# A change to a kernel

A Trainium2 kernel in raw Bass. Each change is traced through the code before it is run; then its result is given, and at the end why.

## The inputs

From the reference program:

~~~python
kernel_name = 'mk_seq_postln_d4_jaxref_r8_ac17f0'
~~~

The reference program's inputs, by name, type and shape:

~~~text
L0_attn_x: float32 [8, 256, 128]
L0_attn_ig_w: float32 [8, 16, 16]
L0_attn_ig_b: float32 [8, 16]
L0_attn_ag_w: float32 [8, 16, 16]
L0_attn_ag_b: float32 [8, 16]
L0_attn_a_param: float32 [128]
L0_ffn_wqkv: float32 [2, 128, 1536]
L0_ffn_q_scale: float32 [2, 64]
L0_ffn_k_scale: float32 [2, 64]
L0_ffn_wo: float32 [2, 512, 128]
L0_ffn_ln_g: float32 [2, 128]
L0_ffn_ln_b: float32 [2, 128]
L0_ffn_w1: float32 [2, 128, 682]
L0_ffn_b1: float32 [2, 682]
L0_ffn_w2: float32 [2, 341, 128]
L0_ffn_b2: float32 [2, 128]
L1_attn_W_in: float32 [128, 512]
L1_attn_conv_w: float32 [256, 1, 4]
L1_attn_conv_b: float32 [256]
L1_attn_W_xproj: float32 [256, 33]
L1_attn_w_dt: float32 [256]
L1_attn_b_dt: float32 [256]
L1_attn_A_log: float32 [256, 16]
L1_attn_D_param: float32 [256]
L1_attn_W_out: float32 [256, 128]
L1_ffn_w_router: float32 [128, 32]
L1_ffn_w_gate: float32 [32, 128, 128]
L1_ffn_w_up: float32 [32, 128, 128]
L1_ffn_w_down: float32 [32, 128, 128]
L2_attn_la_wqs: float32 [16, 128, 64]
L2_attn_la_wks: float32 [16, 128, 64]
L2_attn_la_wvs: float32 [16, 128, 64]
L2_attn_la_pw: float32 [1024, 128]
L2_attn_la_pb: float32 [128]
L2_attn_la_g: float32 [128]
L2_attn_la_b: float32 [128]
L2_attn_lf_w1: float32 [128, 512]
L2_attn_lf_b1: float32 [512]
L2_attn_lf_w2: float32 [512, 128]
L2_attn_lf_b2: float32 [128]
L2_attn_lf_g: float32 [128]
L2_attn_lf_b: float32 [128]
L2_attn_sa_wqs: float32 [16, 128, 64]
L2_attn_sa_wks: float32 [16, 128, 64]
L2_attn_sa_wvs: float32 [16, 128, 64]
L2_attn_sa_pw: float32 [1024, 128]
L2_attn_sa_pb: float32 [128]
L2_attn_sa_g: float32 [128]
L2_attn_sa_b: float32 [128]
L2_attn_pf_w1: float32 [128, 512]
L2_attn_pf_b1: float32 [512]
L2_attn_pf_w2: float32 [512, 128]
L2_attn_pf_b2: float32 [128]
L2_attn_pf_g: float32 [128]
L2_attn_pf_b: float32 [128]
L2_ffn_router_w: float32 [8, 128]
L2_ffn_rg: float32 [8, 128, 512]
L2_ffn_ru: float32 [8, 128, 512]
L2_ffn_rd: float32 [8, 512, 128]
L2_ffn_sg: float32 [128, 1024]
L2_ffn_su: float32 [128, 1024]
L2_ffn_sd: float32 [1024, 128]
L3_attn_w_qkv: float32 [128, 384]
L3_attn_w_o: float32 [128, 128]
L3_attn_log_xi: float32 [16]
L3_ffn_weight: float32 [128, 128]
L3_ffn_alpha: float32 [1]
L3_ffn_bias: float32 [128]
~~~

## The kernel

This version passes the check below. Parts that the changes do not touch are left out, as marked.

~~~python
from collections import namedtuple
from contextlib import ExitStack
import numpy as np
import concourse.bass as bass
from concourse import mybir
F32 = mybir.dt.float32
I32 = mybir.dt.int32
BF16 = mybir.dt.bfloat16
ALU = mybir.AluOpType
ACT = mybir.ActivationFunctionType
AX = mybir.AxisListType
P = 128
B, L, D = 8, 256, 128
T = B * L
NT = T // P
TPB = L // P
# ... lines 17 to 24 left out
DIN, NS, NCONV = 2 * D, 16, 4
XP = 2 * NS + 1
E1, C1 = 32, (5 * T + 4 * 32 - 1) // (4 * 32)
E2, C2, IR, IS = 8, 5 * T // (4 * 8), 4 * D, 8 * D
# ... lines 29 to 35 left out
        self.sem, self.per = sem, per
    def at(self, i, c):
        return i * self.per + c + 1
# ... lines 39 to 45 left out
    for k, (sem, word) in enumerate(zip(pool, spec.split(), strict=False)):
# ... lines 47 to 54 left out
def tables():
# ... lines 56 to 69 left out
    by_key = lambda ok: np.concatenate([np.where(ok.T, f(0), f(NEG))[0:P], np.where(ok.T, f(0), f(NEG))[P:, P:]], 1)
# ... lines 71 to 77 left out
    out["pos"] = t.reshape(TPB, P).T
# ... lines 79 to 87 left out
    at, off = {}, 0
    for n, a in tables().items():
        at[n] = (off, a.shape[1])
# ... lines 91 to 93 left out
def norm_dve(dve, s, n, i, y, turned=True):
    norm_stats(dve, s, n, i, y)
    norm_apply(dve, s, n, i, y, turned)
# ... lines 97 to 100 left out
        last = dve.bn_stats(n.st[:, t, :], y[:, t, :])
# ... lines 102 to 106 left out
        last = dve.bn_aggr(n.mv[:, t, :], n.st[:, t, :])
    last.then_inc(s.agg.sem, 1)
def norm_apply(dve, s, n, i, y, turned=True):
    dve.wait_ge(s.rstd.sem, s.rstd.at(i, 1))
    if turned:
# ... lines 112 to 115 left out
        last = dve.tensor_scalar(n.xn[:, t, :], y[:, t, :], n.mv[:, t, 0:1], n.rstd[:, t:t + 1],
                                 ALU.subtract, ALU.mult)
# ... lines 118 to 134 left out
        last = pe.transpose(psT[:, t * P:(t + 1) * P], n.xn[:, t, :], n.ident)
# ... lines 136 to 140 left out
def norm_buffers(ctx, nc, net, keep=False, in_psum=True):
    sb = lambda name, shape: ctx.enter_context(nc.sbuf_tensor(net.name(name), shape, F32))
# ... lines 143 to 155 left out
def stage_recurrence(nc, net, io):
    G, W2 = 4, 2 * L
    with ExitStack() as ctx:
        sb = lambda name, shape: ctx.enter_context(nc.sbuf_tensor(net.name(name), shape, F32))
        gx, ga, a2, cs, p, ip = (sb(k, [P, T]) for k in ("gx", "ga", "decay2", "log_sum", "prefix", "inverse"))
# ... lines 161 to 166 left out
        sem = lambda name: ctx.enter_context(nc.semaphore(net.name(name)))
        ident_in, rest_in, weights_in, bias_in, par_in = (sem(k) for k in ("ident_in", "rest_in", "weights_in", "bias_in", "par_in"))
        x_in = [sem(f"x_in{g}") for g in range(G)]
        s = open_stage(nc, net.pool, "zero:1 in16:1 const:1 x_ps:4 xT_in:4 ga_ps:4 gx_ps:4 gate_a:4 gate_x:4 soft:3 scale:5 block:2 "
                       "log_sum:8 bounded:4 xg:4 decay2:4 prefix:4 inverse:4 less:4 weighed:4 root:4 scaled:4 summed:8 h:4 "
                       "y_ps:4 stats:4 agg:4 dev:4 rstd:4 shift:4 xn:4 xn_ps:4 x_out:4")
        bank, ident = net.bank, net.tab("ident")
# ... lines 174 to 180 left out
        with nc.Block() as block:
            @block.sync
            def _(sp):
# ... lines 184 to 189 left out
                with nc.allow_non_contiguous_dma(reason="a few hundred biases, one to a partition"):
# ... lines 191 to 199 left out
            def _(pool):
# ... lines 201 to 206 left out
                for g in range(G):
                    pool.wait_ge(s.root.sem, s.root.at(0, g + 1))
                    pool.wait_ge(s.weighed.sem, s.weighed.at(0, g + 1))
                    pool.tensor_tensor(gx[:, cols(g)], gx[:, cols(g)], a2[:, cols(g)], ALU.mult).then_inc(s.scaled.sem, 1)
# ... lines 211 to 263 left out
            def _(act):
                with nc.allow_non_contiguous_dma(reason="biases, one to a partition"):
# ... lines 266 to 325 left out
            def _(dve):
# ... lines 327 to 338 left out
                dve.memset(run[:, :], 1.0).then_inc(s.summed.sem, 1)
# ... lines 340 to 351 left out
                dve.wait_ge(s.summed.sem, s.summed.at(0, 1))
# ... lines 353 to 368 left out
                def combine(g):
                    dve.wait_ge(s.scaled.sem, s.scaled.at(0, g + 1))
                    for b in (2 * g, 2 * g + 1):
                        dve.tensor_tensor_scan(ga[:, seq(b)], run[:, 0:L], gx[:, seq(b)], 0.0, ALU.mult, ALU.add).then_inc(s.summed.sem, 1)
                    dve.wait_ge(s.prefix.sem, s.prefix.at(0, g + 1))
                    dve.wait_ge(s.summed.sem, s.summed.at(0, 2 * g + 3))
# ... lines 375 to 405 left out
def stage_local_attention(nc, net, io, l, src, dst):
    with ExitStack() as ctx:
        sb = lambda name, shape: ctx.enter_context(nc.sbuf_tensor(net.name(name), shape, F32))
# ... lines 409 to 425 left out
        s = open_stage(nc, net.pool, "settled:0 clear:1 tables:2 h_built:1 qk_ps:4 squared:4 sums:4 clipped:4 inv_norm:4 cosd:4 sind:4 added:4 roped:4 "
                       "turned:4 qk16:4 qkT:4 v_ps:2 v_ready:2 v_mid:32 scored:4 maxed:4 top16:1 top_parts:1 top_ps:1 top_row:1 shifted:4 exped:4 "
                       "mixed:4 row_inv:4 o_ready:4 oT_ps:2 oT_ready:2 y_ready:1 x_updated:1")
        bank, ident = [b[:, :] for b in net.bank], net.tab("ident")
# ... lines 430 to 450 left out
        with nc.Block() as block:
# ... lines 452 to 464 left out
            def _(pool):
# ... lines 466 to 471 left out
                def rotate(i, p, t, follows=True):
                    if follows:
                        pool.wait_ge(s.turned.sem, s.turned.at(i - 2, 2 * t + 2))
                    for m in (2 * t, 2 * t + 1):
                        pool.wait_ge(s.sind.sem, s.sind.at(i, m + 1))
                        pool.tensor_tensor(rot[:, p, m, :], rc[:, m % 2, :], rs[:, m % 2, :], ALU.add).then_inc(s.added.sem, 1)
                    flat = lambda ap: ap[:, 2 * t:2 * t + 2, :].rearrange("p m h -> p (m h)")
                    pool.wait_ge(s.sums.sem, s.sums.at(i, 2 * t + 2))
                    settle(pool, s)
                    pool.tensor_scalar(flat(ss), flat(ss), 1e-24, None, ALU.max).then_inc(s.clipped.sem, 2)
                    pool.wait_ge(s.clipped.sem, s.clipped.at(i, 2 * t + 2))
                    pool.tensor_tensor(flat(rn), flat(ss), net.neghalf[:, 0:2 * LH], ALU.pow).then_inc(s.inv_norm.sem, 2)
                    pool.wait_ge(s.inv_norm.sem, s.inv_norm.at(i, 2 * t + 2))
                    for m in (2 * t, 2 * t + 1):
                        pool.wait_ge(s.added.sem, s.added.at(i, m + 1))
# ... lines 487 to 493 left out
                for m in range(4):
                    first_norms(m)
                    if m == 1:
                        for k in range(2):
                            pool.wait_ge(s.added.sem, s.added.at(0, k + 1))
# ... lines 499 to 508 left out
            def _(pe):
# ... lines 510 to 519 left out
                def turn(i, p, m, to=X):
# ... lines 521 to 523 left out
                    last.then_inc(s.turned.sem, 1)
# ... lines 525 to 658 left out
            def _(act):
# ... lines 660 to 668 left out
                def copy_qk16(i, m, of=X):
                    act.wait_ge(s.turned.sem, s.turned.at(i, m + 1))
# ... lines 671 to 741 left out
            def _(dve):
# ... lines 743 to 745 left out
                def rotate(i, m, bank_of=X):
                    t, j = m // 2, m % 2
                    dve.wait_ge(s.squared.sem, s.squared.at(i, m + 1))
                    dve.wait_ge(s.added.sem, s.added.at(i, max(0, m - 1)))
# ... lines 750 to 798 left out
                def add_parts(m):
                    dve.wait_ge(s.sind.sem, s.sind.at(0, m + 1))
                    dve.tensor_tensor(rot[:, 0, m, :], rc[:, m % 2, :], rs[:, m % 2, :], ALU.add).then_inc(s.added.sem, 1)
                def scale(m):
                    dve.wait_ge(s.added.sem, s.added.at(0, m + 1))
# ... lines 804 to 831 left out
def stage_gated_mlp(nc, net, io, l, x, final):
    with ExitStack() as ctx:
        sb = lambda name, shape: ctx.enter_context(nc.sbuf_tensor(net.name(name), shape, F32))
        C = len(HCH)
        hT, hn, xn, z, both = sb("hT", [P, L]), sb("hn", [P, 2, L]), sb("xn", [P, TPB, D]), sb("z", [P, L]), sb("both", [P, 2, L])
# ... lines 837 to 841 left out
        s = open_stage(nc, net.pool, f"h_clear:1 h_built:{B} h_ps:{B} ag_ps:{B * C} gelu:{B * C} u_ready:{B * C} mlp_ps:{B} both:{B} summed:{B} z_ps:{B} "
                       + prefixed("own_", STEPS) + prefixed("end_", STEPS))
        s_own, s_end = part(s, "own_"), part(s, "end_")
        ident, sm = net.tab("ident"), net.small
# ... lines 846 to 853 left out
        with nc.Block() as block:
            @block.gpsimd
            def _(pool):
# ... lines 857 to 863 left out
                def add_both(b):
                    if b >= 2:
                        pool.wait_ge(s.summed.sem, s.summed.at(0, b - 1))
                    pool.tensor_tensor(both[:, b % 2, :], x[:, cols(b)], net.xT[:, cols(b)], ALU.add).then_inc(s.both.sem, 1)
# ... lines 868 to 911 left out
            def _(pe):
# ... lines 913 to 933 left out
                def down(b):
                    pe.wait_ge(s.u_ready.sem, s.u_ready.at(0, C * (b + 1)))
                    pe.wait_ge(s.summed.sem, s.summed.at(0, b))
# ... lines 937 to 939 left out
                def turn_z(b):
                    pe.wait_ge(s.summed.sem, s.summed.at(0, b + 1))
# ... lines 942 to 966 left out
            def _(dve):
# ... lines 968 to 989 left out
                def add(b):
                    dve.wait_ge(s.mlp_ps.sem, s.mlp_ps.at(0, b + 1))
                    if final:
                        dve.wait_ge(s.both.sem, s.both.at(0, b + 1))
                        dve.wait_ge(s.z_ps.sem, s.z_ps.at(0, b))
                    dst, old = (z[:, :], both[:, b % 2, :]) if final else (x[:, cols(b)], x[:, cols(b)])
                    dve.scalar_tensor_tensor(dst, out_bank[:, 0:L], sm("b2", l), old, ALU.add, ALU.add).then_inc(s.summed.sem, 1)
# ... lines 997 to 1019 left out
        sb = lambda name, shape: ctx.enter_context(nc.sbuf_tensor(net.name(name), shape, F32))
# ... lines 1021 to 1065 left out
                        pad(i + 1)
                    conv(i)
            @block.vector
            def _(dve):
                dve.wait_ge(net.ld_w, net.w_ready)
                for i in range(B):
                    at = 2 * (NCONV - 1) * i
                    for j in range(1, NCONV):
                        for c in range(2):
                            if j == 1:
                                dve.wait_ge(s.first.sem, s.first.at(0, 2 * i + c + 1))
                            else:
                                dve.wait_ge(s.taps.sem, s.taps.at(0, at + 2 * (j - 2) + c + 1))
                            dve.scalar_tensor_tensor(acc[:, i % 2, c, :], xp[:, i % 2, c, j:j + L], net.conv_w[:, c, j:j + 1], acc[:, i % 2, c, :], ALU.mult, ALU.add)\
                                .then_inc(s.taps.sem, 1)
    close_stage(nc, net.pool)
def stage_scan(nc, net, io, xc, sz):
    with ExitStack() as ctx:
        sb = lambda name, shape: ctx.enter_context(nc.sbuf_tensor(net.name(name), shape, F32))
# ... lines 1085 to 1098 stand in the diff
        sem = lambda name: ctx.enter_context(nc.semaphore(net.name(name)))
# ... lines 1100 to 1106 stand in the diff
        both = lambda ap: ap.unsqueeze(1).to_broadcast([P, 2, L])
        dA = [bank[k][:, :].rearrange("p (c t) -> p c t", c=2) for k in range(RD)]
        c_bank, turn_bank, y_bank = bank[3], bank[4], bank[7]
        sum_bank = lambda i: bank[5 + i % 2]
        ssm_bank = lambda g: bank[6] if g == 0 else y_bank
# ... lines 1112 to 1118 stand in the diff
        tiles = lambda i: range(TPB * i, TPB * (i + 1))
        with nc.Block() as block:
            @block.sync
            def _(sp):
                def rows_out(g):
                    sp.wait_ge(s.ssm.sem, s.ssm.at(0, g + 1))
                    sp.dma_start(b_dram[:, group_of(g)], ssm[1:1 + NS, group_of(g)]).then_inc(b_out[g], 16)
                rows_out(0)
                for q in range(CHUNKS):
                    i, k = q * CH // NS, q * CH % NS
                    if q in (4, 6, 8):
                        rows_out(q // 2 - 1)
                    if q % (2 * NS // CH) == 0:
                        sp.wait_ge(b_out[i // 2], 16)
                    if q >= 4:
                        sp.wait_ge(s.inject.sem, s.inject.at(0, CH * (q - 3)))
                    sp.dma_start(b_all[:, q % 4, :, :], b_dram[k:k + CH, i * L:(i + 1) * L].partition_broadcast(P)).then_inc(b_in[q % 4], 16)
            @block.gpsimd
            def _(pool):
                def inject(n):
                    q = n // CH
                    if n % NS == 0:
                        pool.wait_ge(s.dx.sem, s.dx.at(0, n // NS + 1))
                    if n % CH == 0:
                        pool.wait_ge(b_in[q % 4], 16 * (q // 4 + 1))
                    if n >= R:
                        pool.wait_ge(s.state.sem, s.state.at(0, n - R + 1))
                    pool.tensor_tensor(dB[:, n % R, :, :], dx[:, :, seq(n)], both(b_all[:, q % 4, n % CH, :]), ALU.mult).then_inc(s.inject.sem, 1)
                def rstd_of(i):
                    of = slice(TPB * i, TPB * (i + 1))
                    pool.wait_ge(s.agg.sem, s.agg.at(0, i + 1))
# ... lines 1150 to 1157 stand in the diff
            @block.tensor
            def _(pe):
                pe.wait_ge(net.ld_w, net.w_ready)
                def project_in(g):
                    if g >= 1:
                        pe.wait_ge(s.ssm.sem, s.ssm.at(0, g))
                    if g >= 3:
                        pe.wait_ge(s.top.sem, s.top.at(0, 2 * g))
                        pe.wait_ge(s.abs.sem, s.abs.at(0, 2 * g))
                    for c in range(2):
                        last = pe.matmul(ssm_bank(g)[0:XP, :], net.w_xproj[:, c, :], xc[:, c, group_of(g)], start=(c == 0), stop=(c == 1))
                    last.then_inc(s.ssm_ps.sem, 1)
                def step_size(g, c):
                    pe.wait_ge(s.ssm.sem, s.ssm.at(0, g + 1))
                    if g >= 2 and c == 1:
                        pe.wait_ge(s.top.sem, s.top.at(0, 2 * g + 1))
                        pe.wait_ge(s.abs.sem, s.abs.at(0, 2 * g + 1))
                    pe.matmul(dt_bank(g, c)[:, :], net.w_dt[:, c * P:(c + 1) * P], ssm[0:1, group_of(g)], start=True, stop=True).then_inc(s.dt_ps.sem, 1)
                def columns(of, to):
                    for j, t in enumerate(range(of.start, of.stop)):
                        last = pe.matmul(to[:, j * NS:(j + 1) * NS], ssm[:, tok(t)], ident[0:XP, 1 + NS:XP], start=True, stop=True)
                    last.then_inc(s.cc_ps.sem, 1)
                project_in(0)
                for c in range(2):
                    step_size(0, c)
                columns(early, bank[2])
                project_in(1)
                for c in range(2):
# ... lines 1186 to 1192 stand in the diff
                    for t in range(TPB):
                        for c in range(2):
# ... lines 1195 to 1208 stand in the diff
                        if k == 0 and i >= 2:
                            pe.wait_ge(s.y2.sem, s.y2.at(0, i - 1))
                        for t in range(TPB):
                            for c in range(2):
# ... lines 1213 to 1220 stand in the diff
                            pe.matmul(sum_bank(i)[:, c * L:(c + 1) * L], skip_w[:, c, :], xc[:, c, seq(n)], start=False, stop=False)
                def project(i):
                    pe.wait_ge(s.y2.sem, s.y2.at(0, i + 1))
                    if i == 0:
                        pe.wait_ge(s.c_cols.sem, s.c_cols.at(0, 2))
                    else:
                        pe.wait_ge(s.x_out.sem, s.x_out.at(0, i))
                    for t in range(TPB):
                        for c in range(2):
                            pe.matmul(y_bank[:, tok(t)], y2[:, c, tok(t)], net.w_out[:, c, :], start=(c == 0), stop=False)
                        last = pe.matmul(y_bank[:, tok(t)], net.xT[:, i * L + t * P:i * L + (t + 1) * P], ident, start=False, stop=True)
                    last.then_inc(s.y_ps.sem, 1)
                def turn_back(i):
                    pe.wait_ge(s.xn.sem, s.xn.at(0, i + 1))
                    for t in range(TPB):
                        last = pe.transpose(y_bank[:, L + t * P:L + (t + 1) * P], net.x_tok[:, i * L + t * P:i * L + (t + 1) * P], ident)
                    last.then_inc(s.xn_ps.sem, 1)
                for n in range(LAST + LAG):
                    i, k = n // NS, n % NS
                    if 1 <= n <= LAST and by_token(n - 1):
                        turn(n - 1)
                    if n < LAST and not by_token(n):
                        c_row(n)
                    if n >= LAG:
                        add(n - LAG)
                    if n in LATE:
                        what, g, c = LATE[n]
                        if what == "in":
                            project_in(g)
                        else:
                            step_size(g, c)
                    if n == 14:
# ... lines 1253 to 1259 stand in the diff
                project(B - 1)
                turn_back(B - 1)
            @block.scalar
            def _(act):
                act.wait_ge(net.ld_w, net.w_ready)
                def keep(g):
                    act.wait_ge(s.ssm_ps.sem, s.ssm_ps.at(0, g + 1))
                    act.activation(ssm[:, group_of(g)], ssm_bank(g)[0:XP, :], ACT.Copy).then_inc(s.ssm.sem, 1)
                def magnitude(g, c):
                    act.wait_ge(s.dt_ps.sem, s.dt_ps.at(0, 2 * g + c + 1))
                    act.activation(delta[:, c, group_of(g)], dt_bank(g, c)[:, :], ACT.Abs, bias=net.b_dt[:, c:c + 1]).then_inc(s.abs.sem, 1)
                def below_one(g):
                    of = delta[:, :, group_of(g)]
                    act.wait_ge(s.abs.sem, s.abs.at(0, 2 * g + 2))
                    act.activation(of, of, ACT.Exp, scale=-1.0).then_inc(s.tail.sem, 1)
                def log_of(g, done):
                    of = delta[:, :, group_of(g)]
                    act.wait_ge(s.tail.sem, s.tail.at(0, done))
                    act.activation(of, of, ACT.Ln, bias=1.0).then_inc(s.tail.sem, 1)
                act.activation(a_exp[:, :, :], net.a_log[:, :, :], ACT.Exp).then_inc(s.a_exp.sem, 1)
                keep(0)
                for c in range(2):
                    magnitude(0, c)
                below_one(0)
                log_of(0, 1)
                act.wait_ge(s.a_ready.sem, s.a_ready.at(0, 1))
                act.wait_ge(s.first.sem, s.first.at(0, 1))
                def decay(n):
                    i, k = n // NS, n % NS
                    if k == 0:
                        act.wait_ge(s.delta.sem, s.delta.at(0, i + 1))
                    if n >= RD:
                        act.wait_ge(s.state.sem, s.state.at(0, n - RD + 1))
                    for c in range(2):
# ... lines 1294 to 1305 stand in the diff
                def update(i):
                    act.wait_ge(s.xn_ps.sem, s.xn_ps.at(0, i + 1))
                    act.activation(net.xT[:, i * L:(i + 1) * L], y_bank[:, L:2 * L], ACT.Identity).then_inc(s.x_out.sem, 1)
                decay(0)
                decay(1)
                for n in range(LAST + 1):
                    if n + 2 < LAST:
                        decay(n + 2)
                    if n >= 1 and by_token(n - 1):
                        scale(n - 1)
                    if n < 2:
                        magnitude(1, n)
                    if n == 2:
                        below_one(1)
                    if n - 1 in LATE:
                        what, g, c = LATE[n - 1]
                        if what == "in":
                            keep(g)
                        else:
# ... lines 1325 to 1330 left out
                    if n // NS >= 2 and n % NS == 1:
                        update(n // NS - 2)
# ... lines 1333 to 1335 left out
            def _(dve):
                dve.wait_ge(net.ld_w, net.w_ready)
                for c in range(2):
                    last = dve.tensor_scalar(skip_w[:, c, :], ident, net.d_par[:, c:c + 1], None, ALU.mult)
                last.then_inc(s.skip_w.sem, 1)
                def top(g, c):
                    dve.wait_ge(s.dt_ps.sem, s.dt_ps.at(0, 2 * g + c + 1))
                    dve.wait_ge(s.abs.sem, s.abs.at(0, 2 * g + c + 1))
                    dve.tensor_scalar(dx[:, c, group_of(g)], dt_bank(g, c)[:, :], net.b_dt[:, c:c + 1], 0.0, ALU.add, ALU.max).then_inc(s.top.sem, 1)
                def columns(k, of, bank_of):
                    dve.wait_ge(s.cc_ps.sem, s.cc_ps.at(0, k + 1))
                    wide = (of.stop - of.start) * NS
                    dve.tensor_copy(c_cols[:, of, :].rearrange("p t n -> p (t n)"), bank_of[:, 0:wide]).then_inc(s.c_cols.sem, 1)
                def step(i):
                    g = i // 2
                    of = slice(i * L, (i + 1) * L)
                    dve.wait_ge(s.top.sem, s.top.at(0, 2 * g + 2))
                    dve.wait_ge(s.tail.sem, s.tail.at(0, 2 if g == 0 else groups + g + 1))
                    dve.tensor_tensor(delta[:, :, of], dx[:, :, of], delta[:, :, of], ALU.add).then_inc(s.delta.sem, 1)
                    dve.wait_ge(s.delta.sem, s.delta.at(0, i + 1))
                    dve.tensor_tensor(dx[:, :, of], delta[:, :, of], xc[:, :, of], ALU.mult).then_inc(s.dx.sem, 1)
                dve.wait_ge(s.a_exp.sem, s.a_exp.at(0, 1))
                dve.tensor_scalar(a_neg[:, :, :], a_exp[:, :, :], -1.0, None, ALU.mult).then_inc(s.a_ready.sem, 1)
                for c in range(2):
                    top(0, c)
                columns(0, early, bank[2])
                dve.wait_ge(s.c_cols.sem, s.c_cols.at(0, 1))
                dve.wait_ge(s.top.sem, s.top.at(0, 2))
                for k in range(RD):
                    last = dve.memset(dA[k][:, :, 0:1], 0.0)
                last.then_inc(s.first.sem, 1)
                dve.wait_ge(s.ssm_ps.sem, s.ssm_ps.at(0, 2))
                dve.tensor_copy(ssm[:, group_of(1)], ssm_bank(1)[0:XP, :]).then_inc(s.ssm.sem, 1)
                step(0)
                def scan(n):
# ... lines 1371 to 1387 stand in the diff
                def stats(i):
                    dve.wait_ge(s.y_ps.sem, s.y_ps.at(0, i + 1))
                    for t in tiles(i):
                        last = dve.bn_stats(st[:, t, :], y_bank[:, tok(t % TPB)])
                    last.then_inc(s.stats.sem, 1)
                    dve.wait_ge(s.stats.sem, s.stats.at(0, i + 1))
                    for t in tiles(i):
                        last = dve.bn_aggr(mv[:, t, :], st[:, t, :])
                    last.then_inc(s.agg.sem, 1)
                def normalise(i):
                    dve.wait_ge(s.rstd.sem, s.rstd.at(0, i + 1))
                    for t in tiles(i):
                        last = dve.tensor_scalar(net.x_tok[:, tok(t)], y_bank[:, tok(t % TPB)], mv[:, t, 0:1], rstd[:, t:t + 1], ALU.subtract, ALU.mult)
# ... lines 1401 to 1407 stand in the diff
                    if n >= 1 and not by_token(n - 1):
                        read(n - 1)
                    if n < 2:
                        top(1, n)
                    if n - 1 in LATE and LATE[n - 1][0] == "step":
                        top(*LATE[n - 1][1:])
                    if n == 15:
# ... lines 1415 to 1421 stand in the diff
                gate(B - 1)
                stats(B - 1)
                normalise(B - 1)
    close_stage(nc, net.pool)
def choose_first(dve, link, probs, iota, best, eq, index, hot, n):
    wide = lambda ap: ap.unsqueeze(2).to_broadcast([P, NT, n])
    link(dve.tensor_reduce(best, probs, AX.X, ALU.max))
    link(dve.tensor_tensor(eq, probs, wide(best), ALU.is_ge))
    link(dve.tensor_tensor(eq, eq, iota, ALU.mult))
    link(dve.tensor_reduce(index, eq, AX.X, ALU.min))
    link(dve.tensor_tensor(hot, iota, wide(index), ALU.is_equal))
def running_count(dve, link, net, pre, within, totals, n):
    link(dve.memset(pre[:, 0, :], 0.0))
    for t in range(1, NT):
        link(dve.tensor_tensor(pre[:, t, :], pre[:, t - 1, :], totals[:, t - 1, :], ALU.add))
    link(dve.tensor_tensor(pre[:, :, :], pre[:, :, :], within, ALU.add))
def slots_of(dve, link, b, pre, hot, index, trash, capacity, scatter, gather, accepted):
    link(dve.tensor_tensor(b.tmp, pre, hot, ALU.mult))
# ... lines 1440 to 1449 left out
def stage_switch_experts(nc, net, io):
    with ExitStack() as ctx:
        sb = lambda name, shape, dt=F32: ctx.enter_context(nc.sbuf_tensor(net.name(name), shape, dt))
# ... lines 1453 to 1482 left out
        turned = lambda m, j, c: y_flat[:, kept_at(m, j) + c * P:kept_at(m, j) + (c + 1) * P]
# ... lines 1484 to 1492 left out
        with nc.Block() as block:
            def fold(pe, m):
# ... lines 1495 to 1503 left out
                for n in range(6, GROUPS):
                    fold_free(pe, m, n)
                    to = fold_bank(m, n)
                    if n == 10:
                        pe.wait_ge(s.fold_sb.sem, s.fold_sb.at(0, COPIES * m + 6))
                        for c in range(AH // 2):
                            last = pe.matmul(to[:, 0:D], turned(m, 2, c), w_p[:, c, :], start=(c == 0), stop=(c == AH // 2 - 1))
                    else:
                        half, odd = ((n - 6) % 2, (n - 6) // 2) if n < 10 else ((n - 11) // 2, (n - 11) % 2)
                        for k in range(4):
                            h = 8 * half + 2 * k + odd
                            at = row(h)
                            if n < 10:
                                last = pe.matmul(to[:, k * P:(k + 1) * P], turned(m, 1, h // 2)[at, :], turned(m, 0, h // 2)[at, :], start=True, stop=True)
                            else:
                                last = pe.matmul(to[:, k * P:(k + 1) * P], turned(m, 2, h // 2)[at, :], w_p[at, h // 2, :], start=True, stop=True)
# ... lines 1520 to 1542 left out
            def _(pe):
# ... lines 1544 to 1548 left out
                flat = hot[:, :, :].rearrange("p t e -> p (t e)")
                pe.matmul(bank[1][:, :], net.tab("tri"), flat, start=True, stop=True)
                pe.matmul(bank[2][:, :], net.tab("ones"), flat, start=True, stop=True).then_inc(s.counts.sem, 1)
# ... lines 1552 to 1643 left out
                    dve.tensor_tensor(w_res[m], net.tab("ident"), fold_bank(m, 10)[:, 0:D], ALU.subtract).then_inc(s.w_res.sem, 1)
# ... lines 1645 to 1692 left out
            def _(sp):
                with nc.allow_non_contiguous_dma(reason="biases, one to a partition"):
# ... lines 1695 to 1701 left out
def stage_mha(nc, net, w, mask, src, dst, load=()):
    with ExitStack() as ctx:
        sb = lambda name, shape: ctx.enter_context(nc.sbuf_tensor(net.name(name), shape, F32))
        K = 4
        TURNS = T // (K * P)
# ... lines 1707 to 1723 left out
        bank, ident = net.bank, net.tab("ident")
# ... lines 1725 to 1737 left out
        with nc.Block() as block:
            @block.sync
            def _(sp):
                with nc.allow_non_contiguous_dma(reason="biases, one to a partition, and a small router"):
# ... lines 1742 to 1752 left out
            def _(pe):
# ... lines 1754 to 1756 left out
                def ring(i, k, first, last):
                    for n, what, m, g in items(k, first, last):
# ... lines 1759 to 1763 left out
                        elif g == 0:
# ... lines 1765 to 1802 left out
            def _(act):
# ... lines 1804 to 1806 left out
                def ring(i, here):
                    for n, what, m, g in here:
# ... lines 1809 to 1813 left out
                        elif g == 0:
# ... lines 1815 to 1887 left out
        sb = lambda name, shape: ctx.enter_context(nc.sbuf_tensor(net.name(name), shape, F32))
# ... lines 1889 to 1897 left out
        bank, ident = net.bank, net.tab("ident")
# ... lines 1899 to 2048 left out
def stage_top2_experts(nc, net, io):
    with ExitStack() as ctx:
        sb = lambda name, shape, dt=F32: ctx.enter_context(nc.sbuf_tensor(net.name(name), shape, dt))
# ... lines 2052 to 2068 left out
        s = open_stage(nc, net.pool, f"v:120 logits:1 squares:{NT} mean:1 rms:1 shifted:1 exp:1 hot:1 counts:1 slots:2 rowsT_ps:5 rowsT:5 "
                       f"g_ps:{E2 * FC} u_ps:{E2 * FC} silu:{E2 * FC} hid:{E2 * FC} y_ps:{E2} y_sb:{E2} "
                       f"sg_ps:{SC} su_ps:{SC} s_silu:{SC} s_hid:{SC} shared_ps:1 shared:1 first:{NT} both:{NT} stats:{NT} agg:{B} root:2 rstd:2 "
# ... lines 2072 to 2080 left out
        with nc.Block() as block:
# ... lines 2082 to 2091 left out
            def _(pe):
# ... lines 2093 to 2097 left out
                flat = eq[:, :, :].rearrange("p t e -> p (t e)")
                pe.matmul(bank[1][:, 0:NT * E2], net.tab("tri"), flat, start=True, stop=True)
                pe.matmul(bank[2][:, 0:NT * E2], net.tab("ones"), flat, start=True, stop=True).then_inc(s.counts.sem, 1)
# ... lines 2101 to 2201 left out
            def _(dve):
# ... lines 2203 to 2251 left out
                def combine(i):
# ... lines 2253 to 2256 left out
                    for t in range(TPB * i, TPB * (i + 1)):
                        dve.wait_ge(s.first.sem, s.first.at(0, t + 1))
                        dve.scalar_tensor_tensor(yg1[:, t, :], yg2[:, t, :], p2[:, t:t + 1], yg1[:, t, :], ALU.mult, ALU.add).then_inc(s.both.sem, 1)
                    for t in range(TPB * i, TPB * (i + 1)):
                        dve.wait_ge(s.both.sem, s.both.at(0, t + 1))
# ... lines 2262 to 2321 left out
def stage_decayed_attention(nc, net, io):
    with ExitStack() as ctx:
        sb = lambda name, shape: ctx.enter_context(nc.sbuf_tensor(net.name(name), shape, F32))
# ... lines 2325 to 2341 left out
        s = open_stage(nc, net.pool, "clear:2 rate0:1 rate:1 decay:1 proj:2 v_ready:2 products:2 wide:2 turned:4 qkT:4 "
                       "cast:4 scored:12 maxed:12 top16:1 top_parts:1 top_ps:1 top_row:1 shifted:16 exped:16 mixed:2 o_wide:2 o_ps:2 "
                       "row_inv:2 o_ready:2 oT_ps:1 oT_ready:1 " + NORM)
        bank, ident = [b[:, :] for b in net.bank], net.tab("ident")
# ... lines 2346 to 2358 left out
        with nc.Block() as block:
# ... lines 2360 to 2389 left out
            def _(pe):
# ... lines 2391 to 2396 left out
                def turn(i, m):
# ... lines 2398 to 2403 left out
                    last.then_inc(s.turned.sem, 1)
# ... lines 2405 to 2460 left out
                def by_token(i):
# ... lines 2462 to 2477 left out
                def run(i, p, ahead, behind):
# ... lines 2479 to 2484 left out
                    if behind:
                        if not ahead:
                            pe.wait_ge(s.x_updated.sem, s.x_updated.at(i - 1, 0))
                        by_token(i - 1)
# ... lines 2489 to 2554 left out
                by_token(B - 1)
# ... lines 2556 to 2559 left out
            def _(act):
# ... lines 2561 to 2563 left out
                def take(i, p, t):
                    act.wait_ge(s.turned.sem, s.turned.at(i, 0))
# ... lines 2566 to 2572 left out
                def copy_qk(i, p, m):
                    which, t = TURN[m]
                    act.wait_ge(s.turned.sem, s.turned.at(i, m + 1))
# ... lines 2576 to 2624 left out
            def _(dve):
# ... lines 2626 to 2638 left out
                def rotate(i):
                    dve.wait_ge(s.turned.sem, s.turned.at(i, 0))
# ... lines 2641 to 2711 left out
def stage_ternary(nc, net, io, out):
    with ExitStack() as ctx:
        sb = lambda name, shape: ctx.enter_context(nc.sbuf_tensor(net.name(name), shape, F32))
        pos, neg, mag, wT = (sb(k, [P, P]) for k in ("above", "below", "magnitude", "ternaryT"))
        w, alpha, bias = ternary_inputs(net)
        part_sum, delta, mdelta = sb("abs_sum", [P, 1]), sb("delta", [P, 1]), sb("minus_delta", [P, 1])
# ... lines 2718 to 2720 left out
        bank, ident = net.bank, net.tab("ident")
# ... lines 2722 to 2724 left out
        with nc.Block() as block:
# ... lines 2726 to 2761 left out
            def _(dve):
# ... lines 2763 to 2765 left out
                dve.tensor_scalar(delta[:, :], bank[0][:, 0:1], 1.0 / (D * D), 0.7, ALU.mult, ALU.mult)
                dve.tensor_scalar(mdelta[:, :], bank[0][:, 0:1], 1.0 / (D * D), -0.7, ALU.mult, ALU.mult).then_inc(v.sem, 1)
                dve.wait_ge(v.sem, v.at(0, 1))
                dve.tensor_scalar(pos[:, :], w, delta[:, :], None, ALU.is_gt)
# ... lines 2770 to 2796 left out
def network(nc, io, out):
    at, width = table_layout()
    with ExitStack() as ctx:
        sb = lambda name, shape: ctx.enter_context(nc.sbuf_tensor(name, shape, F32))
        net = Shared()
        net.count = 0
# ... lines 2803 to 2805 left out
        net.name = name
        net.tabs = sb("tabs", [P, width])
        net.tab = lambda n: net.tabs[:, at[n][0]:at[n][0] + at[n][1]]
        net.xT, net.x_tok = sb("xT", [P, T]), sb("x_tok", [P, T])
        net.neghalf, net.eps = sb("neghalf", [P, 64]), sb("eps", [P, 64])
        net.ident16, net.lmask16, net.cmask16 = (ctx.enter_context(nc.sbuf_tensor(k, [P, w], BF16)) for k, w in (
            ("ident16", P), ("lmask16", L + P), ("cmask16", L + P)))
        net.pick16 = ctx.enter_context(nc.sbuf_tensor("pick16", [P, PART], BF16))
        net.bank = [ctx.enter_context(nc.psum_tensor(f"bank{k}", [P, 512], F32)) for k in range(8)]
        sem = lambda name: ctx.enter_context(nc.semaphore(name))
        net.ld_x, net.ld_w, net.ld_moe, net.ld_a, net.out_done = (sem(n) for n in ("ld_x", "ld_w", "ld_moe", "ld_a", "out_done"))
        net.pool = [sem(f"stage_signal_{k}") for k in range(60)]
        net.loads_sp, net.loads_moe = [], []
        net.ld_s, net.ld_s_count = sem("ld_s"), 0
        net.xw = sb("x_work", [P, T])
# ... lines 2821 to 2830 left out
        net.small = lambda key, l: small[key, l][:, :]
        net.w_in, net.w_out, net.w_xproj = sb("w_in", [P, 2 * DIN]), sb("w_out", [P, 2, D]), sb("w_xproj", [P, 2, XP])
        net.conv_w, net.conv_b, net.w_dt = sb("conv_w", [P, 2, NCONV]), sb("conv_b", [P, 2]), sb("w_dt", [1, DIN])
        net.b_dt, net.a_log, net.d_par = sb("b_dt", [P, 2]), sb("a_log", [P, 2, NS]), sb("d_par", [P, 2])
# ... lines 2835 to 2841 left out
        net.w_router = sb("w_router", [P, E1])
        net.loads_sp.append((net.w_router[:, :], io["L1_ffn_w_router"]))
        net.moe_w = [sb(f"moe_w{k}", [P, E1, P]) for k in range(3)]
        net.loads_moe = [(net.moe_w[k][:, :, :], io[nm].rearrange("e h f -> h e f"))
                         for k, nm in enumerate(("L1_ffn_w_gate", "L1_ffn_w_up", "L1_ffn_w_down"))]
        net.moved, net.stored, net.fetched, net.rows_in, net.zeroed = (sem(k) for k in ("moved", "stored", "fetched", "rows_in", "zeroed"))
        net.slots = [nc.dram_tensor(f"slots{k}", [SLOTS + (k + 1) * T, D], F32, kind="Internal").ap() for k in range(2)]
        net.slots_out = [nc.dram_tensor(f"slots_out{k}", [SLOTS, D], F32, kind="Internal").ap() for k in range(2)]
        net.zero = sb("zero", [P, 512])
        net.loads2, net.loads3 = [], []
        net.ld_w2, net.ld_w3, net.moved2, net.fetched2, net.ld_xi, net.ld_t = (
            sem(k) for k in ("ld_w2", "ld_w3", "moved2", "fetched2", "ld_xi", "ld_t"))
        net.stored2 = [sem(f"stored2_{k}") for k in range(2)]
        net.zero_ready = 16 * 2 * (SLOTS // 512)
        first_layer = ExitStack()
        fb = lambda name, shape: first_layer.enter_context(nc.sbuf_tensor(name, shape, F32))
        net.wqkv = [fb(f"wqkv{l}", [P, 3 * INNER]) for l in range(DEPTH)]
        net.wo = [fb(f"wo{l}", [P, INNER // P, D]) for l in range(DEPTH)]
# ... lines 2860 to 2862 left out
        net.gates = [fb(k, [P, P]) for k in ("ig_blocks", "ag_blocks")] + [fb(k, [P, 1]) for k in ("ig_b", "ag_b", "a_par")]
        net.w1 = [fb(f"w1_{l}", [P, 2 * HID]) for l in range(DEPTH)]
        net.w2 = [fb(f"w2_{l}", [P, len(HCH), D]) for l in range(DEPTH)]
# ... lines 2866 to 2869 left out
        net.w_ready = 16 * len(net.loads_sp)
        stage_load(nc, net, io)
        stage_recurrence(nc, net, io)
        stage_local_attention(nc, net, io, 0, net.xT, net.xw)
        stage_gated_mlp(nc, net, io, 0, net.xw, False)
        stage_local_attention(nc, net, io, 1, net.xw, net.xw)
        stage_gated_mlp(nc, net, io, 1, net.xw, True)
        first_layer.close()
        with ExitStack() as scope:
            xc, sz = (scope.enter_context(nc.sbuf_tensor(k, [P, 2, T], F32)) for k in ("xc", "silu_z"))
            stage_scan_inputs(nc, net, io, xc, sz)
            stage_scan(nc, net, io, xc, sz)
        net.router2, net.sg, net.su, net.sd = sb("router2", [P, E2]), sb("sg", [P, IS]), sb("su", [P, IS]), sb("sd", [P, IS // P, D])
        net.w_qkv3, net.w_o3 = sb("w_qkv3", [P, 3 * D]), sb("w_o3", [P, D])
# ... lines 2884 to 2890 left out
        stage_mha(nc, net, w["la"], None, net.xT, net.xw, net.loads3)
        stage_relu_mlp(nc, net, w["lf"], net.xw, False, split, joined)
        stage_mha(nc, net, w["sa"], net.tab("blk8"), net.xw, net.xw)
        stage_relu_mlp(nc, net, w["pf"], net.xw, True, back, rows)
# ... lines 2895 to 2898 left out
def second_weights(nc, net, io, scope):
# ... lines 2900 to 2920 left out
    flat = lambda k: net.moe_w[k][:, :, :].rearrange("p e f -> p (e f)").rearrange("p (e i) -> p e i", e=E2)
    net.loads3 = [(flat(0), io[f + "rg"].rearrange("e h i -> h e i")), (flat(1), io[f + "ru"].rearrange("e h i -> h e i")),
# ... lines 2923 to 2959 left out
~~~

## The check

Each version is built for the chip and then run in the instruction-level simulator with its race detector on. The run must end, and the outputs must be finite and agree with the reference within bounds. A version can fail by a data race, a semaphore race, a deadlock, NaN or inf, wrong values, a read of memory that it has not written, or a refusal by the build. The simulator fills memory that was never written with NaN and refuses most reads of bytes that still belong to an earlier tile. The race detector takes semaphore waits and drains, with what follows from them, as order. Queue order serves between TensorE's matmuls and transposes, except in the row-tile case below; on another engine it does not order a compute instruction's write after an earlier compute instruction's read, whatever the distance. It also counts as data races, when nothing orders them, two engines on one PSUM bank and 32-partition quadrant, reads included; two matmuls from different row tiles of one tiling mode into one bank and quadrant; and two Pool instructions in which different Q7 cores both read or both write the same 16 partitions, the cores being counted from each operand's start partition. A wait on an engine's compute instruction covers its earlier compute instructions. Most reads of SBUF or PSUM bytes last written under another tensor's name are refused, padding included.

## Change 1, to the kernel above

~~~diff
--- before.py
+++ after.py
@@ -1085,14 +1085,15 @@
         G = 2 * L
         groups = T // G
         LAST = B * NS
-        R, RD, RT, LAG = 4, 3, 3, 4
+        R, RD, RC, RT, LAG = 4, 3, 2, 6, 6
         CH = 4
         CHUNKS = LAST // CH
         ssm, b_all = sb("x_ssm", [XP, T]), sb("b_rows", [P, 4, CH, L])
         c_cols = sb("c_cols", [P, NT, NS])
-        delta, dx, skip_w, y2 = sb("delta", [P, 2, T]), sb("delta_x", [P, 2, T]), sb("skip_w", [P, 2, P]), sb("y2", [P, 2, L])
+        delta, dx, skip_w = sb("delta", [P, 2, T]), sb("delta_x", [P, 2, T]), sb("skip_w", [P, 2, P])
         dB, h = (sb(k, [P, R, 2, L]) for k in ("inject", "state"))
-        hc, hcT = net.xw[:, 0:R * 2 * L].rearrange("p (r c t) -> p r c t", r=R, c=2), sb("by_token", [P, RT, TPB, 2 * P])
+        hc, hcT = net.xw[:, 0:RC * 2 * L].rearrange("p (r c t) -> p r c t", r=RC, c=2), sb("by_token", [P, RT, TPB, 2 * P])
+        y2 = net.xw[:, RC * 2 * L:(RC + 1) * 2 * L].rearrange("p (c t) -> p c t", c=2)
         a_neg, a_exp = sb("a_neg", [P, 2, NS]), sb("a_exp", [P, 2, NS])
         st, mv, ve, rstd = sb("n_st", [P, NT, 6]), sb("n_mv", [P, NT, 2]), sb("n_ve", [P, NT]), sb("n_rstd", [P, NT])
         b_dram = nc.dram_tensor(net.name("b_rows_dram"), [NS, T], F32, kind="Internal").ap()
@@ -1100,7 +1101,7 @@
         b_out, b_in = [sem(f"b_out{g}") for g in range(groups)], [sem(f"b_in{q}") for q in range(4)]
         s = open_stage(nc, net.pool, f"first:1 a_exp:1 a_ready:1 skip_w:1 ssm_ps:{groups} ssm:{groups} dt_ps:{2 * groups} abs:{2 * groups} tail:{2 * groups} top:{2 * groups} "
                        f"delta:{B} dx:{B} cc_ps:2 c_cols:2 inject:{LAST} decay:{LAST} state:{LAST} "
-                       f"c_ps:{LAST // 2} readout:{LAST // 2} turned:{LAST // 2} scaled:{LAST // 2} added:{LAST} "
+                       f"c_ps:{LAST // 4} readout:{LAST // 4} turned:{LAST * 3 // 4} scaled:{LAST * 3 // 4} summed:{LAST} added:{LAST} "
                        f"y2:{B} y_ps:{B} stats:{B} agg:{B} var_eps:{B} rstd:{B} xn:{B} xn_ps:{B} x_out:{B}")
         bank, ident = net.bank, net.tab("ident")
         flat = lambda ap: ap.rearrange("p c t -> p (c t)")
@@ -1112,7 +1113,13 @@
         dt_bank = lambda g, c: y_bank if g >= 2 else bank[c] if g == 0 else bank[5 + c]
         early, late = slice(0, NT // groups), slice(NT // groups, NT)
         LATE = {2: ("in", 2, 0), 4: ("step", 2, 0), 6: ("step", 2, 1), 8: ("in", 3, 0), 10: ("step", 3, 0), 12: ("step", 3, 1)}
-        by_token = lambda n: n % 2 == 0
+        by_token = lambda n: n % 4 != 3
+        tokens = lambda n: n // 4 * 3 + min(n % 4 + 1, 3)
+        channels = lambda n: (n + 1) // 4
+        opens_pair = lambda n: n % 4 == 0 and n % NS != 0
+        closes_pair = lambda n: n % 4 == 1 and n % NS != 1
+        pairs = lambda n: sum(closes_pair(m) for m in range(n + 1))
+        adds = lambda n: sum(not opens_pair(m) for m in range(n + 1))
         seq = lambda n: slice(n // NS * L, (n // NS + 1) * L)
         group_of = lambda g: slice(g * G, (g + 1) * G)
         tok = lambda t: slice(t * P, (t + 1) * P)
@@ -1150,8 +1157,14 @@
                     pool.tensor_tensor(ve[:, of], mv[:, of, 1], net.eps[:, 0:TPB], ALU.add).then_inc(s.var_eps.sem, 1)
                     pool.wait_ge(s.var_eps.sem, s.var_eps.at(0, i + 1))
                     pool.tensor_tensor(rstd[:, of], ve[:, of], net.neghalf[:, 0:TPB], ALU.pow).then_inc(s.rstd.sem, 1)
+                def pair_sum(n):
+                    pool.wait_ge(s.scaled.sem, s.scaled.at(0, tokens(n)))
+                    one, two = (hcT[:, (tokens(m) - 1) % RT, :, :] for m in (n - 1, n))
+                    pool.tensor_tensor(two, one, two, ALU.add).then_inc(s.summed.sem, 1)
                 for n in range(LAST):
                     inject(n)
+                    if n >= 6 and closes_pair(n - 6):
+                        pair_sum(n - 6)
                     if n >= NS and n % NS == 12:
                         rstd_of(n // NS - 1)
                 rstd_of(B - 1)
@@ -1186,7 +1199,7 @@
                     step_size(1, c)
                 pe.wait_ge(s.skip_w.sem, s.skip_w.at(0, 1))
                 def turn(n):
-                    j = n // 2
+                    j = tokens(n) - 1
                     pe.wait_ge(s.state.sem, s.state.at(0, n + 1))
                     if j >= 1:
                         pe.wait_ge(s.scaled.sem, s.scaled.at(0, j))
@@ -1195,14 +1208,20 @@
                             last = pe.transpose(turn_bank[:, t * 2 * P + c * P:t * 2 * P + (c + 1) * P], h[:, n % R, c, tok(t)], ident)
                     last.then_inc(s.turned.sem, 1)
                 def c_row(n):
-                    k, j = n % NS, n // 2
+                    k, j = n % NS, channels(n) - 1
                     if j >= 1:
                         pe.wait_ge(s.readout.sem, s.readout.at(0, j))
                     pe.matmul(c_bank[:, 0:L], ident[0:XP, 1 + NS + k:2 + NS + k].to_broadcast([XP, P]), ssm[:, seq(n)], start=True, stop=True).then_inc(s.c_ps.sem, 1)
                 def add(n):
-                    i, k, j = n // NS, n % NS, n // 2
+                    i, k = n // NS, n % NS
+                    if opens_pair(n):
+                        return
                     if by_token(n):
-                        pe.wait_ge(s.scaled.sem, s.scaled.at(0, j + 1))
+                        j = tokens(n) - 1
+                        if closes_pair(n):
+                            pe.wait_ge(s.summed.sem, s.summed.at(0, pairs(n)))
+                        else:
+                            pe.wait_ge(s.scaled.sem, s.scaled.at(0, j + 1))
                         if k == 0 and i < 2:
                             pe.wait_ge(s.top.sem, s.top.at(0, 3 + i))
                             pe.wait_ge(s.abs.sem, s.abs.at(0, 3 + i))
@@ -1213,8 +1232,9 @@
                                 last = pe.matmul(sum_bank(i)[:, c * L + t * P:c * L + (t + 1) * P], hcT[:, j % RT, t, c * P:(c + 1) * P], ident,
                                                  start=(k == 0 and t == 0 and c == 0), stop=False)
                     else:
+                        j = channels(n) - 1
                         pe.wait_ge(s.readout.sem, s.readout.at(0, j + 1))
-                        last = pe.matmul(sum_bank(i)[:, :], ident, flat(hc[:, j % R, :, :]), start=False, stop=(k == NS - 1))
+                        last = pe.matmul(sum_bank(i)[:, :], ident, flat(hc[:, j % RC, :, :]), start=False, stop=(k == NS - 1))
                     last.then_inc(s.added.sem, 1)
                     if k == 0:
                         for c in range(2):
@@ -1253,7 +1273,7 @@
                         pe.wait_ge(s.top.sem, s.top.at(0, 2 * groups))
                         pe.wait_ge(s.abs.sem, s.abs.at(0, 2 * groups))
                         columns(late, y_bank)
-                    if 1 <= i < B and k == 7:
+                    if 1 <= i < B and k == 9:
                         project(i - 1)
                     if 1 <= i < B and k == 15:
                         turn_back(i - 1)
@@ -1294,12 +1314,16 @@
                         last = act.activation(dA[n % RD][:, c, 1:L], delta[:, c, i * L + 1:(i + 1) * L], ACT.Exp, scale=a_neg[:, c, k:k + 1])
                     last.then_inc(s.decay.sem, 1)
                 def scale(n):
-                    i, k, j = n // NS, n % NS, n // 2
+                    i, k, j = n // NS, n % NS, tokens(n) - 1
                     act.wait_ge(s.turned.sem, s.turned.at(0, j + 1))
                     if n == 0 or n == 2 * NS:
                         act.wait_ge(s.c_cols.sem, s.c_cols.at(0, 1 + (n > 0)))
                     if j >= RT:
-                        act.wait_ge(s.added.sem, s.added.at(0, 2 * (j - RT) + 1))
+                        m = (j - RT) // 3 * 4 + (j - RT) % 3
+                        if opens_pair(m):
+                            act.wait_ge(s.summed.sem, s.summed.at(0, pairs(m + 1)))
+                        else:
+                            act.wait_ge(s.added.sem, s.added.at(0, adds(m)))
                     for t in range(TPB):
                         last = act.activation(hcT[:, j % RT, t, :], turn_bank[:, t * 2 * P:(t + 1) * 2 * P], ACT.Copy, scale=c_cols[:, TPB * i + t, k:k + 1])
                     last.then_inc(s.scaled.sem, 1)
@@ -1371,17 +1395,19 @@
                     dve.wait_ge(s.inject.sem, s.inject.at(0, n + 1))
                     dve.wait_ge(s.decay.sem, s.decay.at(0, n + 1))
                     if n >= R and by_token(n - R):
-                        dve.wait_ge(s.turned.sem, s.turned.at(0, (n - R) // 2 + 1))
+                        dve.wait_ge(s.turned.sem, s.turned.at(0, tokens(n - R)))
+                    elif n >= R:
+                        dve.wait_ge(s.readout.sem, s.readout.at(0, channels(n - R)))
                     dve.tensor_tensor_scan(flat(h[:, n % R, :, :]), flat(dA[n % RD]), flat(dB[:, n % R, :, :]), 0.0, ALU.mult, ALU.add).then_inc(s.state.sem, 1)
                 def read(n):
-                    j = n // 2
+                    j = channels(n) - 1
                     dve.wait_ge(s.state.sem, s.state.at(0, n + 1))
                     dve.wait_ge(s.c_ps.sem, s.c_ps.at(0, j + 1))
-                    if j >= R:
-                        dve.wait_ge(s.added.sem, s.added.at(0, 2 * (j - R) + 2))
-                    dve.tensor_tensor(hc[:, j % R, :, :], h[:, n % R, :, :], both(c_bank[:, 0:L]), ALU.mult).then_inc(s.readout.sem, 1)
+                    if j >= RC:
+                        dve.wait_ge(s.added.sem, s.added.at(0, adds(n - 4 * RC)))
+                    dve.tensor_tensor(hc[:, j % RC, :, :], h[:, n % R, :, :], both(c_bank[:, 0:L]), ALU.mult).then_inc(s.readout.sem, 1)
                 def gate(i):
-                    dve.wait_ge(s.added.sem, s.added.at(0, NS * (i + 1)))
+                    dve.wait_ge(s.added.sem, s.added.at(0, adds(NS * (i + 1) - 1)))
                     if i >= 1:
                         dve.wait_ge(s.y_ps.sem, s.y_ps.at(0, i))
                     dve.tensor_tensor(y2[:, :, :], sum_bank(i)[:, :].rearrange("p (c t) -> p c t", c=2), sz[:, :, i * L:(i + 1) * L], ALU.mult).then_inc(s.y2.sem, 1)
@@ -1401,7 +1427,7 @@
                     last.then_inc(s.xn.sem, 1)
                 for n in range(LAST + 1):
                     i, k = n // NS, n % NS
-                    if 1 <= i < B and k == 5:
+                    if 1 <= i < B and k == 7:
                         gate(i - 1)
                     if n < LAST:
                         scan(n)
@@ -1415,7 +1441,7 @@
                         columns(1, late, y_bank)
                     if k == 8 and i + 1 < B:
                         step(i + 1)
-                    if 1 <= i < B and k == 9:
+                    if 1 <= i < B and k == 11:
                         stats(i - 1)
                     if 1 <= i < B and k == 14:
                         normalise(i - 1)
~~~

### Trace

**1. The hunks, in order.**
- Constants and buffers: `R, RD, RC, RT, LAG = 4, 3, 2, 6, 6`. `hcT` goes from 3 to 6 slots, `hc` from 4 to 2 slots of `net.xw`, and `y2` becomes a view of `net.xw`.
- `open_stage`: counts change for `c_ps`, `readout`, `turned`, `scaled`; `summed` is new.
- Lambdas: `by_token` becomes `n % 4 != 3`; `tokens`, `channels`, `opens_pair`, `closes_pair`, `pairs`, `adds` are new.
- Pool: new `pair_sum(n)`, called as `pair_sum(n - 6)` in the inject loop.
- PE: `turn`, `c_row`, `add` are re-indexed; `add` skips openers and waits on `summed` for closers; `project` moves from k 7 to 9.
- ACT: the slot-reuse wait in `scale`.
- DVE: waits in `scan`, `read`, `gate`; `gate` moves to k 7 and `stats` to k 11.

**2. Buffers.** `net.xw` is [128, 2048]. `hc` takes columns 0 to 1023 and `y2` 1024 to 1535, so they are disjoint and in bounds. `gate` writes `y2` on DVE before `project` reads it on PE, behind `s.y2`. The next `gate(i)` waits `s.y_ps.at(0, i)`, which covers `project(i-1)`. `hcT` grows from 6144 to 12288 bytes per partition and `y2` gives back 2048, a net 4096. The table width and several tensors are left out, so the SBUF total cannot be formed.

**3. Index functions.** For n = 0, 1, 2, 3, 4, 5, `tokens` gives 1, 2, 3, 3, 4, 5, and `channels` gives 0, 0, 0, 1, 1, 1. Openers within a sequence are k = 4, 8, 12 and closers k = 5, 9, 13. Hence there are 3 pairs per sequence and 24 over 8 sequences: `pairs(5)` = 1, `pairs(13)` = 3, `pairs(125)` = 24. `adds(15)` = 13. Steps k = 0 (with `start`) and k = 15 (with `stop`) are never openers, so both flags are still issued.

**4. The semaphore base.** `at(0, c)` returns c + 1, and the first `down(0)` of the MLP waits `s.summed.at(0, 0)`, which is 1. That fits a signal opened at 1, though the opening code is left out. On that reading `at(0, c)` means c increments. The new `summed` is used in the same way, and the stage now has 32 words against 60 pool signals.

**5. Slot reuse of `hcT`.** Does `scale` overwrite a slot still being read? For n = 8, j = tokens(8) − 1 = 6, slot 0, and m = (0)//3*4 + 0 = 0. Step 0 is not an opener, so the wait is `added` at `adds(0)` = 1. For n = 12, j = 9, slot 3, m = 4, an opener. Its only reader is `pair_sum(5)`, and the wait is `summed` at `pairs(5)` = 1. For n = 13, m = 5, whose slot Pool rewrites and PE reads; the wait is `added` at `adds(5)` = 5, the adds of 0, 1, 2, 3 and 5. Every former reader is covered.

**6. `pair_sum` itself.** For n = 5 it waits `scaled` at `tokens(5)` = 5, so slots 3 and 4 are both written. The add is SBUF to SBUF on Pool, all partitions from 0, in place element for element. PE's `add(5)` waits `summed` at 1 before reading slot 4. Pool touches no PSUM here, which the Trainium skill's PSUM page requires.

**7. `h` and `hc` reuse.** `scan(n)` waits `turned` at `tokens(n - 4)` or `readout` at `channels(n - 4)`. For n = 7 it is `readout` 1, made by `read(3)` in DVE's iteration 4, so it is already issued. `read(11)` has j = 2 and waits `added` at `adds(3)` = 4, covering the reader of `hc` slot 0. `c_row` waits the previous `readout`, and `turn` waits the previous `scaled`, so banks 3 and 4 each have one user at a time.

**8. The sum banks.** `gate(i)` waits `adds(16(i+1) − 1)` = 13(i+1), and `add(16(i+2))` waits `y2` at i + 1 before reusing that bank. For i = 0 and 1, `top` and `abs` at 3 and 4 free banks 5 and 6 from `dt_bank(1, c)`. No conflict is found.

**9. A middle trip, i = 1.** DVE's `gate(0)` at n = 23 needs `add(15)`, in PE's iteration 21. That iteration first needs `turn(20)`, thus `scan(20)`, issued earlier. `add(13)` at PE 19 needs `pair_sum(13)` at Pool's n = 19, behind `inject(19)`, which needs `scan(15)`. `project(0)` falls at PE 25, `stats(0)` at DVE 27 and `rstd_of(0)` at Pool 28. No cycle forms in the middle.

**10. The last trips.** PE runs `for n in range(LAST + LAG)`, n = 0 to 133, so `add(n - LAG)` reaches 127. Pool runs `for n in range(LAST)`, n = 0 to 127, with `if n >= 6 and closes_pair(n - 6): pair_sum(n - 6)`. Its last argument is therefore 121. Step 121 is k = 9, a closer, so pair 23 is made. Step 125 is k = 13, 125 % 4 = 1, also a closer, and would need Pool n = 131, which the loop never reaches.

**11. Is there a Pool tail that makes it?** The diff prints the end of the Pool body: after the loop stands only `rstd_of(B - 1)`, and `@block.tensor` follows. `summed` is incremented nowhere else in this stage. It receives 23 increments.

**12. Who waits for the 24th?** `add(125)` at PE n = 131 is a closer and runs `pe.wait_ge(s.summed.sem, s.summed.at(0, pairs(n)))` with `pairs(125)` = 24. With an opening value of 1, the wait is for 25 and the semaphore stops at 24. PE then never issues adds 125 to 127.

**13. What else stops.** `gate(7)` on DVE waits `added` at 104, which needs `add(127)`. PE's `project(7)` is behind the stuck wait, so `y_ps` 8 never comes, `stats(7)` does not run, and Pool's `rstd_of(7)` waits `agg` 8 for ever. `scale` needs no 24th sum: its last by-token step is 126, with m = 118, so ACT's own loop is not the blocker. The hang is independent of timing.

**14. Weighing.** The slot, bank and view reuse inspected closes on printed waits. The SBUF total stays open because of left-out sizes, with only 4 KiB of growth. The missing last pair sum is certain on every schedule: PE's `add(125)` waits for an increment that no instruction makes. The forecast is a hang near the end of the scan stage.

Verdict before the run: it deadlocks (chance of passing: 2 in 100).

### Result

The version deadlocked.

~~~text
DeadlockException: Deadlock detected!
simulate(): machine quiescent with 43 timeline(s) still parked — deadlock:
  core 0 I-10002: parked on SemWait { wait: SyncWait { sync_type: semaphore, id: 127, ant_name: Some("stage_signal_22"), wait_mode: sem_ge_imm, wait_value: Some(105), wait_reg: None }, receive_overhead_ns: 11 }
  core 0 I-10025: parked on SemWait { wait: SyncWait { sync_type: semaphore, id: 97, ant_name: Some("barrier_Pool_Activation_PE_DVE_SP_release"), wait_mode: sem_ge_imm, wait_value: Some(1), wait_reg: None }, receive_overhead_ns: 0 }
  core 0 I-7139: parked on SemWait { wait: SyncWait { sync_type: semaphore, id: 131, ant_name: Some("stage_signal_26"), wait_mode: sem_ge_imm, wait_value: Some(9), wait_reg: None }, receive_overhead_ns: 35 }
  core 0 I-8351: parked on SemWait { wait: SyncWait { sync_type: semaphore, id: 126, ant_name: Some("stage_signal_21"), wait_mode: sem_ge_imm, wait_value: Some(25), wait_reg: None }, receive_overhead_ns: 29 }
[cut]
~~~

## Trying a fix

Steps 10 to 13 found this. `stage_signal_21` is `summed`, parked at 25 for `add(125)`; `stage_signal_22` is `added`, at 105 for `gate(7)`; `stage_signal_26` is `agg`, at 9 for `rstd_of(7)`. The message is cut. Pool must make `pair_sum(125)` before its last `rstd_of`.

~~~diff
--- before.py
+++ after.py
@@ -1168,4 +1168,5 @@
                     if n >= NS and n % NS == 12:
                         rstd_of(n // NS - 1)
+                pair_sum(LAST - 3)
                 rstd_of(B - 1)
             @block.tensor
~~~

The new call waits `scaled` for 95 increments, which `scale(125)` completes without needing the missing sum. It makes the 24th `summed`, so `add(125)` to `add(127)` bring `added` to 104 increments, and `gate(7)`, `stats(7)` and `rstd_of(7)` follow. No buffer grows, and the earlier pairs keep their places. The remaining risk is a race or a value fault in later code that the hang hid; the printed slot and bank waits show none. Chance of passing: 93 in 100.

The patched version passed the check.

The pass confirms that the one missing pair sum was the whole fault that the check could see, and it bears out the forecast that no race or value fault lay behind the hang. The patched version was not run on a chip. The patch cures the fault: `pair_sum(LAST - 3)` supplies the 24th increment, adds no wait elsewhere, and gives up no part of the change.

## Why change 1 failed

The rule comes from the code: a wait for at least a count passes only if the increments already made, with those that instructions can still make, bring the semaphore to that count. Before the change Pool had no part in the sums: for the term of a step `add` waited only for ACT's `scaled` or DVE's `readout` (its other waits, at k = 0, free the sum bank), and both of those loops run over `range(LAST + 1)`, which reaches step 127.

A chip would hang too; the Trainium skill's page on debugging hangs names unsatisfiable semaphore waits as a usual cause (not run).

The trace in hindsight. The forecast was right. Steps 10 to 12 decided it, and step 13 named the followers that the message then showed.

Recounted: 32 signal words, 13 adds per sequence, 24 pairs, `scale(126)` with j = 95 and m = 118, and a net 4096 bytes. These hold.

Step 4's opening value of 1 rested on left-out lines; the printed wait values fit `at(0, c)` being c + 1. Step 2 left the SBUF total open; the failing version reached the simulator, so space was no obstacle. The slot, bank and view reuse of steps 2 and 5 to 8 was traced as sound, and the patched version passed with it unchanged.

To carry over. When work is delayed by a fixed number of trips inside a loop, evaluate its argument on the last trip and compare the total increments with the last consumer's wait. Here Pool's loop lacked the six extra trips that PE's `range(LAST + LAG)` had, and nothing after the loop made up for them.
